# A change to a kernel

A Trainium2 kernel in raw Bass. Each change is traced through the code before it is run; then its result is given, and at the end why.

## The inputs

From the reference program:

~~~python
kernel_name = 'mk_sandwich_d1_jaxref_r8_0ef9d7'
~~~

The reference program's inputs, by name, type and shape:

~~~text
L0_attn_x: float32 [4, 1024, 128]
L0_attn_Wq: float32 [128, 128]
L0_attn_bq: float32 [128]
L0_attn_Wk: float32 [128, 32]
L0_attn_bk: float32 [32]
L0_attn_Wv: float32 [128, 32]
L0_attn_bv: float32 [32]
L0_attn_ln_g: float32 [128]
L0_attn_ln_b: float32 [128]
L0_attn_Wo: float32 [128, 128]
L0_attn_bo: float32 [128]
L0_ffn_Wq: float32 [128, 128]
L0_ffn_bq: float32 [128]
L0_ffn_Wk: float32 [128, 128]
L0_ffn_bk: float32 [128]
L0_ffn_Wv: float32 [128, 128]
L0_ffn_bv: float32 [128]
L0_ffn_Wo: float32 [128, 128]
L0_ffn_bo: float32 [128]
L0_ffn_gW: float32 [128, 8]
L0_ffn_gb: float32 [8]
L0_ffn_W1: float32 [8, 128, 256]
L0_ffn_b1: float32 [8, 256]
L0_ffn_W2: float32 [8, 256, 128]
L0_ffn_b2: float32 [8, 128]
L0_ffn_ln1_g: float32 [128]
L0_ffn_ln1_b: float32 [128]
L0_ffn_ln2_g: float32 [128]
L0_ffn_ln2_b: float32 [128]
~~~

## The kernel

This version passes the check below. Parts that the changes do not touch are left out, as marked.

~~~python
import concourse.bass as bass
from concourse import mybir
from contextlib import ExitStack
FP32 = mybir.dt.float32
BF16 = mybir.dt.bfloat16
ALU = mybir.AluOpType
ACT = mybir.ActivationFunctionType
AX = mybir.AxisListType
B, N, D = 4, 1024, 128
P = 128
H, HD = 16, 8
E, FF = 8, 256
NT = N // P
HG = 4
UNITS = B * H // HG
UPB = H // HG
CH = 512
NC = N // CH
# ... lines 19 to 21 left out
ROWS = NB * HD
MROWS = 3
VW = H * (HD + 1)
VPAD = VW + 24
SCALE = float(HD) ** -0.5
EPS = 1e-5
# ... lines 28 to 68 stand in the diff
        done = {}
        t = self.prep(0, -LEAD - OPENING, False)
        done[0] = t
        t = self.prep(1, -LEAD + 1)
        t = self.prep(2, t)
# ... lines 74 to 85 left out
        end = 0
        for b in range(B):
            end = self.experts(b, end)
        self.end = max(self.side) + 1
# ... lines 90 to 92 left out
    def put(self, piece, t, heavy=True):
        if heavy:
            while self.load.get(t, 0) >= (1 if t < LAST - LEAD else 2):
                t += 1
            self.load[t] = self.load.get(t, 0) + 1
        self.side.setdefault(t, []).append(piece)
# ... lines 99 to 107 stand in the diff
        t = self.put(("prep", j, "k", 0), t + 1)
        t = self.put(("prep", j, "k", 1), t + 1)
        self.put(("prep", j, "second"), t + gap(3), False)
        t = self.put(("prep", j, "v", 0), t + 1)
        t = self.put(("prep", j, "v", 1), t + 1)
        return self.put(("prep", j, "store"), t + gap(4), False)
    def outputs(self, kind, b, t):
        self.put((kind, b, "oload"), t, False)
        t = self.put((kind, b, "l"), t + 2)
        t = self.put((kind, b, "o", 0), t + 1)
# ... lines 118 to 134 stand in the diff
        self.put(("moe", b, "top"), t + 3, False)
        return self.put(("moe", b, "wt"), t + 6)
    def experts(self, b, t):
        t = max(t, self.step[("moe", b, "ft")] + 2)
        pieces = []
        for m in range(NC * E + 1):
# ... lines 141 to 147 left out
        for piece in pieces:
# ... lines 149 to 167 left out
scalar_no, vector_no, ln_no, HOME, HELD = {}, {}, {}, {}, {}
SCALAR_PIECES = {"xt": 2, "q": 1, "k": 1, "yt": 2, "ft": 2, "H": 1}
VECTOR_PIECES = {"v", "l", "o", "w", "lg", "wt", "b", "S"}
MAKING = {"xt": 1.0, "yt": 1.0, "ft": 1.0, "q": 1.0, "k": 1.0, "H": 1.0, "v": 1.0, "w": 1.0, "b": 1.0, "S": 1.0,
          "l": 0.1, "o": 0.5, "lg": 0.6, "wt": 0.1, "max": 0.1}
READING = {"xt": 1.0, "yt": 1.0, "ft": 1.0, "q": 1.4, "k": 1.4, "H": 0.7, "v": 0.7, "w": 0.7, "b": 0.7, "S": 0.7,
# ... lines 174 to 176 left out
class Banks:
# ... lines 178 to 181 left out
    def product(self, piece, reader, count, making, reading):
        no = scalar_no if reader == "scalar" else vector_no
        no[piece] = len(no)
        runs = [range(k, k + count) for k in range(POOL_BANKS - count + 1)]
        first = min(runs, key=lambda run: (max(self.free[k] for k in run), sum(self.free[k] for k in run)))
        if piece[0] == "T":
            any_two = sorted(sorted(range(POOL_BANKS), key=lambda k: (self.free[k], k))[:count])
            at = [max(self.clock["PE"], max(self.free[k] for k in of) + HANDOVER) for of in (first, any_two)]
            if at[1] + APART < at[0]:
                first = any_two
                reading += APART
        start = max([self.clock["PE"]] + [self.free[k] + HANDOVER for k in first])
        self.clock["PE"] = start + making
        self.clock[reader] = max(self.clock[reader], self.clock["PE"] + HANDOVER) + reading
        HELD[piece] = [self.holder[k] for k in first if self.holder[k] is not None]
        HOME[piece] = list(first)
        for k in first:
# ... lines 199 to 219 stand in the diff
        stage_ = piece_[2]
        if stage_ in SCALAR_PIECES:
            banks.product(piece_, "scalar", SCALAR_PIECES[stage_], MAKING[stage_], READING[stage_])
        elif stage_ in VECTOR_PIECES:
            banks.product(piece_, "vector", 1, MAKING[stage_], READING[stage_])
        elif stage_.startswith("ln"):
            ln_no[piece_] = len(ln_no)
            banks.work("vector", 2.3 if len(piece_) == 3 else 1.2)
# ... lines 228 to 237 stand in the diff
             wq2, bq2, wk2, bk2, wv2, bv2, wo2, bo2, gw, gb, w1, b1, w2, b2,
             l1g, l1b, l2g, l2b, out_d):
    ctx = ExitStack()
    def sb(name, shape, dt=FP32):
        return ctx.enter_context(nc.sbuf_tensor(name, shape, dt))
    def dram(name, shape, dt):
        return nc.dram_tensor(name, shape, dt, kind="Internal").ap()
    def sem(name):
        return ctx.enter_context(nc.semaphore(name))
    with ctx:
# ... lines 248 to 254 stand in the diff
        wo_s = [sb(f"wo{a}", [P, D]) for a in range(2)]
        bq_s = [sb(f"bq{a}", [P, 1]) for a in range(2)]
        bqs_s = [sb(f"bqs{a}", [P, 1]) for a in range(2)]
        bk_s = [sb(f"bk{a}", [P, 1]) for a in range(2)]
# ... lines 259 to 273 left out
        X = sb("X", [P, B, N])
        XH = sb("XH", [P, B, N])
        xT = sb("xT", [P, N])
        qk = [sb(f"{name}f", [P, N]) for name in "qk"]
        parts = [[sb(f"part{t}{j}", [P, N], BF16) for j in range(3)] for t in range(2)]
        vsb = [sb(f"vsb{k}", [P, NT, VPAD]) for k in range(VRING)]
        QB = [sb(f"Q{k}", [P, 2, N], BF16) for k in range(QRING)]
# ... lines 281 to 290 stand in the diff
        xTm = [sb(f"xTm{k}", [P, N]) for k in range(2)]
        hT = [sb(f"hT{k}", [P, 2, CH]) for k in range(2)]
        lg, ge = sb("lg", [P, NT, E]), sb("ge", [P, NT, E])
        wt = [sb(f"wt{k}", [P, NT, E]) for k in range(2)]
# ... lines 295 to 298 left out
        nmean, rstd, dif, var = (sb(name, [P, NT]) for name in ("nmean", "rstd", "dif", "var"))
        PS = ctx.enter_context(nc.psum_tensor("PS", [P, 8, CH], FP32))
        x_loaded = [sem(f"x{b}_loaded") for b in range(B)]
        weights_loaded = [sem(f"weights{a}_loaded") for a in range(2)]
        const_ready, halves_ready, const_dve = sem("const_ready"), sem("halves_ready"), sem("const_dve")
        cleared, ones_ready, biases_ready = sem("cleared"), sem("ones_ready"), sem("biases_ready")
        scalar_ready, scalar_taken = sem("scalar_ready"), sem("scalar_taken")
        vector_ready, vector_taken = sem("vector_ready"), sem("vector_taken")
# ... lines 307 to 313 stand in the diff
        rest_ready, second_ready, parts_ready = sem("rest_ready"), sem("second_ready"), sem("parts_ready")
        stats_ready, norm_done, xhb_ready = sem("stats_ready"), sem("norm_done"), sem("xhb_ready")
        shifted, exp_ready, wt_ready = sem("shifted"), sem("exp_ready"), sem("wt_ready")
        dve_chain, pool_chain = sem("dve_chain"), sem("pool_chain")
        block = ctx.enter_context(nc.Block())
        reached = {}
        def wait(eng, signal, value):
            if value > reached.get((id(eng), id(signal)), 0):
                reached[(id(eng), id(signal))] = value
                eng.wait_ge(signal, value)
        class Chain:
            def __init__(self, eng, counts):
                self.eng, self.counts, self.n = eng, counts, 0
            def link(self, ins):
                self.n += 1
                ins.then_inc(self.counts, 1)
                self.eng.wait_ge(self.counts, self.n)
# ... lines 331 to 356 left out
        def pair(piece):
            return PS[:, HOME[piece][0]:HOME[piece][1] + 1, :]
        def halves(x):
            return x[:, :].rearrange("p (c n) -> p c n", c=2)
        def spread(x):
            return x.rearrange("p (t d) -> p t d", d=D)
        def each(v, n):
# ... lines 364 to 377 stand in the diff
                    wait(pe, scalar_taken if reader == "scalar" else vector_taken, no + 1)
                return HOME[piece]
            def new_narrow(piece):
                return PS[:, new_banks(piece)[0], :]
            def transposes(of, src):
                for t in range(NT):
# ... lines 384 to 416 stand in the diff
                for hp in range(2):
                    rows = slice(64 * hp, 64 * hp + ROWS + MROWS)
                    ins = nc.tensor.matmul(PS[:, of[hp], o:CH], k[rows, g, kt * P:(kt + 1) * P],
                                           q[rows, g, c * CH + o:(c + 1) * CH],
                                           start=True, stop=not diagonal)
                if diagonal:
                    for part in (lower, upper):
                        for hp in range(2):
                            rows = slice(64 * hp, 64 * hp + 64)
                            ins = nc.tensor.matmul(PS[:, of[hp], o:o + P], part[rows, 0, :],
# ... lines 427 to 438 stand in the diff
                    pe.wait_ge(acc_copied, ENDED[t - 1])
                for h in range(HG):
                    head = HG * gr + h
# ... lines 442 to 448 stand in the diff
                a, b = PREPS[j]
                if stage == "xt":
                    if j == 0:
                        pe.wait_ge(const_ready, 3)
                    wait(pe, norm_done, ln_no[("prep", j, "ln")] + 1)
                    transposes(new_banks(piece), XH[:, b, :]).then_inc(scalar_ready, 1)
                elif stage in ("q", "k"):
                    c = piece[3]
                    wait(pe, weights_loaded[a], LOADED[a])
                    wait(pe, scalar_taken, scalar_no[("prep", j, "xt")] + 1)
# ... lines 459 to 461 left out
                elif stage == "v":
# ... lines 463 to 468 left out
                    ins.then_inc(vector_ready, 1)
            def outputs(piece):
                kind, b, stage = piece[:3]
                a = 0 if kind == "out" else 1
                if stage == "l":
                    pe.wait_ge(o_loaded, 32 * (OUTS.index((a, b)) + 1))
                    nc.tensor.transpose(new_narrow(piece)[:, 0:H * NT], L[:, :], ident[:, :]
                                        ).then_inc(vector_ready, 1)
                elif stage == "o":
# ... lines 478 to 481 left out
                    ins.then_inc(vector_ready, 1)
                elif stage == "yt":
                    if kind == "out":
                        wait(pe, norm_done, ln_no[("out", b, "ln1")] + 1)
                    else:
                        wait(pe, vector_taken, vector_no[("moe", b, "o", 1)] + 1)
                    transposes(new_banks(piece), Y).then_inc(scalar_ready, 1)
                elif stage == "w":
# ... lines 490 to 496 left out
                    ins.then_inc(vector_ready, 1)
            def experts(piece):
                _, b, stage = piece[:3]
                if stage == "ft":
                    wait(pe, norm_done, ln_no[("moe", b, "ln4")] + 1)
                    transposes(new_banks(piece), XF).then_inc(scalar_ready, 1)
                elif stage == "lg":
                    wait(pe, scalar_taken, scalar_no[("moe", b, "ft")] + 1)
# ... lines 505 to 508 left out
                    ins.then_inc(vector_ready, 1)
                elif stage == "wt":
                    pe.wait_ge(wt_ready, b + 1)
                    nc.tensor.transpose(new_narrow(piece)[0:NT * E, 0:P],
                                        wt[b % 2][:, :, :].rearrange("p t e -> p (t e)"), ident[:, :]
                                        ).then_inc(vector_ready, 1)
                elif stage == "b":
                    c = piece[3]
                    wait(pe, vector_taken, vector_no[("moe", b, "wt")] + 1)
                    nc.tensor.matmul(new_narrow(piece)[:, :], wT[:, :],
                                     b2_s[:, 4 * c:4 * c + 4, :].rearrange("k t d -> k (t d)"),
                                     start=True, stop=True).then_inc(vector_ready, 1)
# ... lines 521 to 526 left out
                elif stage == "S":
                    m, half = piece[3:]
                    e = m % E
                    wait(pe, scalar_taken, scalar_no[("moe", b, "H", m, 1)] + 1)
                    bank = new_narrow(piece)
                    for t in range(2):
                        tt = 2 * half + t
                        for f in range(2):
                            ins = nc.tensor.matmul(bank[:, t * D:(t + 1) * D], hT[m % 2][:, f, tt * P:(tt + 1) * P],
# ... lines 536 to 544 stand in the diff
                if rows:
                    row_pair(t, 0)
                if -1 <= t < LAST - 1:
                    scores(t + 1, 0)
                for piece in side(t):
                    if piece[0] == "prep":
# ... lines 551 to 560 left out
        def dve_program(dve):
            V = nc.vector
            ch = Chain(dve, dve_chain)
            def taken(piece):
                dve.wait_ge(vector_taken, vector_no[piece] + 1)
# ... lines 566 to 592 stand in the diff
                for t in tiles:
                    ins = V.bn_stats(bnst[no % 2][:, t, :], src[:, t * D:(t + 1) * D])
                ins.then_inc(stats_ready, 1)
            def project(piece):
                _, j, stage = piece[:3]
                a, b = PREPS[j]
                if stage == "ln":
                    if a == 0:
                        dve.wait_ge(x_loaded[b], 16)
                    else:
                        wait(dve, norm_done, ln_no[("out", b, "ln2")] + 1)
                    stats(piece, X[:, b, :], range(NT))
                elif stage == "v":
                    c = piece[3]
                    if j >= VRING and c == 0:
                        pa, pb = PREPS[j - VRING]
                        wait(dve, pv_done, batch_end(pa, pb))
# ... lines 610 to 612 left out
                    V.tensor_tensor(
# ... lines 614 to 616 left out
                        ALU.add).then_inc(vector_taken, 1)
            def outputs(piece):
                kind, b, stage = piece[:3]
                a = 0 if kind == "out" else 1
                if stage == "l":
                    bank = ready(piece)
                    V.reciprocal(rl[:, :, :].rearrange("p t h -> p h t"),
                                 bank[:, 0:H * NT].rearrange("p (h t) -> p h t", t=NT)
                                 ).then_inc(vector_taken, 1)
                elif stage == "o":
                    c = piece[3]
                    n = OUTS.index((a, b))
                    if n and OUTS[n - 1][0] == 0:
                        wait(dve, norm_done, ln_no[("out", OUTS[n - 1][1], "ln2")] + 1)
                    taken((kind, b, "l"))
                    bank = ready(piece)
                    V.tensor_tensor(
# ... lines 634 to 636 left out
                        ALU.mult).then_inc(vector_taken, 1)
# ... lines 638 to 656 left out
            def experts(piece):
                _, b, stage = piece[:3]
# ... lines 659 to 689 left out
                elif stage == "wt":
                    bank = ready(piece)
                    V.tensor_copy(wT[:, :], bank[0:NT * E, 0:P]).then_inc(vector_taken, 1)
                elif stage == "b":
# ... lines 694 to 697 left out
                    V.tensor_tensor(acc[:, of_tiles(c)], bank, XF[:, of_tiles(c)], ALU.add).then_inc(vector_taken, 1)
                elif stage == "S":
                    m, half = piece[3:]
# ... lines 701 to 703 left out
                    for t in range(2):
                        tt = 4 * c + 2 * half + t
                        y = acc[:, tt * D:(tt + 1) * D]
                        ins = V.scalar_tensor_tensor(y, bank[:, t * D:(t + 1) * D], wt[b % 2][:, tt, e:e + 1], y,
                                                     ALU.mult, ALU.add)
                    ins.then_inc(vector_taken, 1)
                elif stage in ("ln5", "ln6"):
                    c = piece[3]
                    if stage == "ln5":
                        taken(("moe", b, "S", E * c + E - 1, 1))
                    else:
# ... lines 715 to 734 stand in the diff
                    else:
# ... lines 736 to 753 stand in the diff
                lo, hi = HOME[("T", t, g)]
                to = PR[t % PRING]
                if hi == lo + 1:
                    A.activation(to[:, 2 * g:2 * g + 2, o:CH], PS[:, lo:hi + 1, o:CH], ACT.Exp).then_inc(scalar_taken, 1)
                else:
                    A.activation(to[:, 2 * g, o:CH], PS[:, lo, o:CH], ACT.Exp)
                    A.activation(to[:, 2 * g + 1, o:CH], PS[:, hi, o:CH], ACT.Exp).then_inc(scalar_taken, 1)
# ... lines 761 to 769 stand in the diff
                if stage == "xt":
                    if j:
                        wait(act, vector_ready, vector_no[("prep", j - 1, "v", 1)] + 1)
                    A.copy(halves(xT), ready(piece)).then_inc(scalar_taken, 1)
                elif stage in ("q", "k"):
# ... lines 775 to 779 left out
                    half = slice(c * CH, (c + 1) * CH)
# ... lines 781 to 785 left out
                elif stage == "second":
                    for i in range(2):
                        act.wait_ge(rest_ready, 4 * j + 2 * i + 2)
                        A.copy(parts[i][1][:, :], qk[i][:, :]).then_inc(second_ready, 1)
            def others(piece):
                kind, b, stage = piece[:3]
                a = 0 if kind == "out" else 1
                if stage == "yt":
                    n = OUTS.index((a, b))
                    if n:
                        pa, pb = OUTS[n - 1]
                        wait(act, vector_ready, vector_no[(("out", "moe")[pa], pb, "w", 1)] + 1)
# ... lines 798 to 804 left out
                    else:
                        A.copy(halves(feat), bank).then_inc(scalar_taken, 1)
                elif stage == "ft":
                    if b > 1:
                        wait(act, scalar_ready, scalar_no[("moe", b - 2, "H", NC * E - 1, 1)] + 1)
                    A.copy(halves(xTm[b % 2]), ready(piece)).then_inc(scalar_taken, 1)
                elif stage == "ge":
                    act.wait_ge(shifted, b + 1)
                    A.activation(ge[:, :, :], lg[:, :, :], ACT.Exp).then_inc(exp_ready, 1)
                elif stage == "H":
                    m, f = piece[3:]
                    old = ("moe", b, "S", m - 2, 1) if m > 1 else ("moe", b - 1, "S", NC * E - 2 + m, 1)
                    if old[1] >= 0:
                        wait(act, vector_ready, vector_no[old] + 1)
                    A.activation(hT[m % 2][:, f, :], ready(piece), ACT.Relu, bias=b1_s[:, m % E, f:f + 1]
                                 ).then_inc(scalar_taken, 1)
            for t in range(FIRST, END + 1):
                if 0 <= t < LAST:
                    exps(t, 0)
                for piece in side(t - 1):
                    if piece[0] == "prep":
                        project(piece)
                    else:
# ... lines 828 to 853 stand in the diff
                G.tensor_tensor(dif[:, of], mean_e, mean_o, ALU.subtract)
                ch.link(G.tensor_tensor(var[:, of], sq_e, sq_o, ALU.add))
                G.tensor_tensor(dif[:, of], dif[:, of], dif[:, of], ALU.mult)
                G.tensor_scalar(nmean[:, of], nmean[:, of], -0.5, 0.0, ALU.mult, ALU.add)
                ch.link(G.tensor_scalar(var[:, of], var[:, of], 1.0 / D, EPS, ALU.mult, ALU.add))
# ... lines 859 to 868 left out
            def project(piece):
                _, j, stage = piece[:3]
                a, b = PREPS[j]
                if stage == "ln":
                    if a == 1:
                        wait(pool, scalar_ready, scalar_no[("prep", PREPS.index((0, b)), "xt")] + 1)
                    normalise(piece, XH[:, b, :], X[:, b, :], range(NT)).then_inc(norm_done, 1)
                elif stage in ("q", "k"):
                    i, c = "qk".index(stage), piece[3]
                    half = slice(c * CH, (c + 1) * CH)
# ... lines 879 to 886 left out
                elif stage == "v" and piece[3] == 1 and a == 1:
                    wait(pool, weights_loaded[1], LOADED[1])
                    wait(pool, scalar_ready, scalar_no[("prep", j, "xt")] + 1)
                    G.tensor_tensor(spread(XH[:, b, :]), spread(XH[:, b, :]), each(bo_s[1], NT), ALU.add
                                    ).then_inc(xhb_ready, 1)
            def others(piece):
                kind, b, stage = piece[:3]
                if stage == "ln1":
                    normalise(piece, Y, Y, range(NT)).then_inc(norm_done, 1)
                elif stage == "ln2":
                    ch.link(normalise(piece, Y, Y, range(NT)))
                    G.tensor_tensor(X[:, b, :], X[:, b, :], Y[:, :], ALU.add).then_inc(norm_done, 1)
                elif stage == "ln4":
                    ch.link(normalise(piece, XF, XF, range(NT)))
                    gain(XF[:, :], l1g_s, l1b_s, NT).then_inc(norm_done, 1)
                elif stage == "ln5":
                    c = piece[3]
                    ch.link(normalise(piece, acc, acc, range(4 * c, 4 * c + 4)))
                    gain(acc[:, of_tiles(c)], l2g_s, l2b_s, 4).then_inc(norm_done, 1)
                elif stage == "ln6":
                    c = piece[3]
                    ch.link(normalise(piece, acc, acc, range(4 * c, 4 * c + 4)))
                    G.tensor_tensor(acc[:, of_tiles(c)], acc[:, of_tiles(c)], X[:, b, of_tiles(c)], ALU.add
                                    ).then_inc(norm_done, 1)
# ... lines 911 to 913 left out
            G.memset(whole[:, :, :], 0.0).then_inc(const_ready, 1)
# ... lines 915 to 924 left out
            G.tensor_copy(identb[:, :], ident[:, :]).then_inc(const_ready, 1)
            done = {}
            for t in range(FIRST, END):
                for piece in side(t):
# ... lines 929 to 932 left out
                    if piece == ("prep", 0, "ln"):
# ... lines 934 to 937 left out
                        G.memset(before_e[:, :, :], 0.0).then_inc(const_dve, 1)
                        pool.wait_ge(const_dve, 1)
                        for e in range(1, E):
                            ins = G.memset(before_e[:, e, 0:e], 1.0)
                        ins.then_inc(const_dve, 1)
                        for a in range(2):
# ... lines 944 to 952 stand in the diff
                k = u % QRING
# ... lines 954 to 984 stand in the diff
                    sp.wait_ge(parts_ready, 2 * j + i + 1)
                    view = st.rearrange("(b u) j c d n -> b c (u j) d n", u=UPB)[b]
                    for c in range(NB):
                        sp.dma_start(view[c], parts[i][which[c]][:, :]).then_inc(parts_stored, 16)
# ... lines 989 to 996 stand in the diff
                view = o_st[a].rearrange("(b u) j r n -> b (u j) r n", u=UPB)[b]
                sp.dma_start(oT[:, :], view[:, 0:HD, :]).then_inc(o_loaded, 16)
                sp.dma_start(L[:, :], view[:, HD, :].rearrange("h (t p) -> h t p", p=P)).then_inc(o_loaded, 16)
            def store_result(b, c):
                sp.wait_ge(norm_done, ln_no[("moe", b, "ln6", c)] + 1)
                sp.dma_start(out_view[b][:, 4 * c:4 * c + 4, :], spread(acc[:, of_tiles(c)])
                             ).then_inc(out_stored[c], 16)
            sp.dma_start(spread(X[:, 0, :]), x_view[0]).then_inc(x_loaded[0], 16)
            for dst, src in loads[0]:
                sp.dma_start(dst, src, allow_slow_non_contiguous=True).then_inc(weights_loaded[0], 16)
            for dst, src in loads[1][:2]:
                sp.dma_start(dst, src, allow_slow_non_contiguous=True).then_inc(weights_loaded[1], 16)
            sp.wait_ge(const_ready, 2)
            for part, of in ((lower, slice(0, 64)), (upper, slice(64, P))):
                for half in range(2):
                    sp.dma_start(part[64 * half:64 * half + 64, :, :], whole[of, :, :]).then_inc(halves_ready, 16)
# ... lines 1013 to 1026 stand in the diff
                    elif piece[2] == "oload":
                        load_outputs(piece[0], piece[1])
# ... lines 1029 to 1035 stand in the diff
                if t == -LEAD:
                    sp.wait_ge(biases_ready, 1)
                    for dst, src in loads[1][2:]:
                        sp.dma_start(dst, src, allow_slow_non_contiguous=True).then_inc(weights_loaded[1], 16)
            for c in range(NC):
                sp.wait_ge(out_stored[c], 16 * B)
        @block.sync
        def _(sp):
            sp_program(sp)
        @block.vector
        def _(dve):
            dve_program(dve)
        @block.scalar
        def _(act):
            act_program(act)
        @block.gpsimd
        def _(pool):
            pool_program(pool)
        @block.tensor
        def _(pe):
# ... lines 1056 to 1073 left out
~~~

## The check

Each version is built for the chip and then run in the instruction-level simulator with its race detector on. The run must end, and the outputs must be finite and agree with the reference within bounds. A version can fail by a data race, a semaphore race, a deadlock, NaN or inf, wrong values, a read of memory that it has not written, or a refusal by the build. The simulator fills memory that was never written with NaN and refuses most reads of bytes that still belong to an earlier tile.

## Change 1, to the kernel above

~~~diff
--- before.py
+++ after.py
@@ -28,41 +28,50 @@
 NEG = -1e30
 AC = 7
 POOL_BANKS = 7
-LEAD = 22
+LEAD = 14
+MX = NT // NC * 4 * MROWS
 QRING, VRING, PRING = 4, 3, 3
 OPENING = 14
 ORDER = [(a, b, g) for a, b, gs in
-         ((0, 0, range(4)), (0, 1, range(4)), (0, 2, range(3)), (1, 0, range(4)), (0, 2, range(3, 4)),
+         ((0, 0, range(4)), (0, 1, range(4)), (0, 2, range(1)), (1, 0, range(4)), (0, 2, range(1, 4)),
           (1, 1, range(4)), (0, 3, range(4)), (1, 2, range(4)), (1, 3, range(4))) for g in gs]
 PREPS = [(0, 0), (0, 1), (0, 2), (1, 0), (1, 1), (0, 3), (1, 2), (1, 3)]
 OUTS = [(0, 0), (0, 1), (1, 0), (0, 2), (1, 1), (0, 3), (1, 2), (1, 3)]
-def steps_of(a):
-    return [(c, kt) for c in range(NC) for kt in range(NT) if a == 1 or kt * P < (c + 1) * CH]
-def rows_of(a):
+SUBS = [(u, c) for u in range(len(ORDER)) for c in range(NC)]
+SUB_NO = {sub: w for w, sub in enumerate(SUBS)}
+def key_tiles(a, c):
+    return range(4 * (c + 1) if a == 0 else NT)
+def rows_of(a, c):
     out = []
-    for qt in range(NT):
+    for qt in range(4 * c, 4 * c + 4):
         for half in range(NC):
             width = min(CH, (qt + 1) * P - half * CH) if a == 0 else CH
             if width > 0:
                 out += [(qt, half, width, g, hp) for g in range(2) for hp in range(2)]
     return out
-STEPS = [steps_of(a) for a in range(2)]
-ROWSOF = [rows_of(a) for a in range(2)]
+KEYS = [[key_tiles(a, c) for c in range(NC)] for a in range(2)]
+ROWSOF = [[rows_of(a, c) for c in range(NC)] for a in range(2)]
 BASE = []
 AT = []
-for u_, (a_, _, _) in enumerate(ORDER):
+for w_, (u_, c_) in enumerate(SUBS):
     BASE.append(len(AT))
-    AT += [(u_, s_) for s_ in range(len(STEPS[a_]))]
+    AT += [(w_, s_) for s_ in KEYS[ORDER[u_][0]][c_]]
 LAST = len(AT)
-ROWS_END = [BASE[u] + len(STEPS[ORDER[u][0]]) - 1 - LEAD for u in range(len(ORDER))]
 UNIT_NO = {unit: u for u, unit in enumerate(ORDER)}
+def steps_in(w):
+    u, c = SUBS[w]
+    return len(KEYS[ORDER[u][0]][c])
+def one_half(w):
+    u, c = SUBS[w]
+    return ORDER[u][0] == 0 and c == 0
+ROWS_END = [BASE[w] + steps_in(w) - 1 - LEAD for w in range(len(SUBS))]
+def unit_base(u):
+    return BASE[SUB_NO[(u, 0)]]
+def unit_end(u):
+    w = SUB_NO[(u, NC - 1)]
+    return BASE[w] + steps_in(w)
 def batch_end(a, b):
-    u = UNIT_NO[(a, b, UPB - 1)]
-    return BASE[u] + len(STEPS[a])
-def batch_base(a, b):
-    return BASE[UNIT_NO[(a, b, 0)]]
-def parity(u):
-    return sum(ORDER[v][0] == ORDER[u][0] for v in range(u)) % 2
+    return unit_end(UNIT_NO[(a, b, UPB - 1)])
 class Schedule:
     def __init__(self):
         self.side, self.load, self.step = {}, {}, {}
@@ -99,9 +108,13 @@
         self.step[piece] = t
         self.rank[piece] = len(self.rank)
         return t
+    def norm(self, piece, t):
+        while any(end in (t + 1, t + 2) for end in ROWS_END):
+            t += 1
+        return self.put(piece, t, False)
     def prep(self, j, t, apart=True):
         gap = lambda k: k if apart else 1
-        self.put(("prep", j, "ln"), t, False)
+        t = self.norm(("prep", j, "ln"), t)
         t = self.put(("prep", j, "xt"), t + gap(4))
         t = self.put(("prep", j, "q", 0), t + gap(2))
         t = self.put(("prep", j, "q", 1), t + 1)
@@ -118,17 +131,17 @@
         return self.put((kind, b, "o", 1), t + 1)
     def out(self, b, t):
         t = self.outputs("out", b, t)
-        self.put(("out", b, "ln1"), t, False)
+        t = self.norm(("out", b, "ln1"), t)
         t = self.put(("out", b, "yt"), t + 4)
         t = self.put(("out", b, "w", 0), t + 2)
         t = self.put(("out", b, "w", 1), t + 1)
-        return self.put(("out", b, "ln2"), t, False)
+        return self.norm(("out", b, "ln2"), t)
     def front(self, b, t):
         t = self.outputs("moe", b, t)
         t = self.put(("moe", b, "yt"), t + 2)
         t = self.put(("moe", b, "w", 0), t + 2)
         t = self.put(("moe", b, "w", 1), t + 1)
-        self.put(("moe", b, "ln4"), t, False)
+        t = self.norm(("moe", b, "ln4"), t)
         t = self.put(("moe", b, "ft"), t + 6)
         t = self.put(("moe", b, "lg"), t + 2)
         self.put(("moe", b, "ge"), t + 1, False)
@@ -199,21 +212,24 @@
             self.free[k], self.holder[k] = self.clock[reader], (reader, no[piece])
     def work(self, engine, cost):
         self.clock[engine] += cost
+def first_query(w, kt):
+    u, c = SUBS[w]
+    return max(0, kt * P - c * CH) if ORDER[u][0] == 0 else 0
 def width_of(t):
-    u, s = AT[t]
-    a = ORDER[u][0]
-    c, kt = STEPS[a][s]
-    return CH - (max(0, kt * P - c * CH) if a == 0 else 0)
+    return CH - first_query(*AT[t])
+def rows_at(w):
+    u, c = SUBS[w]
+    return ROWSOF[ORDER[u][0]][c]
 banks = Banks()
 for t_ in range(FIRST, END):
-    for u_ in range(len(ORDER)):
-        if ROWS_END[u_] + 2 == t_:
-            banks.product(("max", u_), "vector", 1, MAKING["max"], READING["max"])
+    for w_ in range(len(SUBS)):
+        if ROWS_END[w_] + 2 == t_:
+            banks.product(("max", w_), "vector", 1, MAKING["max"], READING["max"])
     if -LEAD <= t_ < LAST - LEAD:
-        u_, s_ = AT[t_ + LEAD]
+        w_, s_ = AT[t_ + LEAD]
         for r_ in range(0, 2):
-            width_ = ROWSOF[ORDER[u_][0]][4 * s_ + r_][2] / CH
-            banks.product(("row", u_, 4 * s_ + r_), "vector", 1, 0.11 * width_, 0.1 + 0.53 * width_)
+            width_ = rows_at(w_)[4 * s_ + r_][2] / CH
+            banks.product(("row", w_, 4 * s_ + r_), "vector", 1, 0.11 * width_, 0.1 + 0.53 * width_)
     if -1 <= t_ < LAST - 1:
         banks.product(("T", t_ + 1, 0), "scalar", 2, 0.25 * width_of(t_ + 1) / CH, 0.2 + 0.73 * width_of(t_ + 1) / CH)
     for piece_ in side(t_):
@@ -228,10 +244,10 @@
     if -1 <= t_ < LAST - 1:
         banks.product(("T", t_ + 1, 1), "scalar", 2, 0.25 * width_of(t_ + 1) / CH, 0.2 + 0.73 * width_of(t_ + 1) / CH)
     if -LEAD <= t_ < LAST - LEAD:
-        u_, s_ = AT[t_ + LEAD]
+        w_, s_ = AT[t_ + LEAD]
         for r_ in range(2, 4):
-            width_ = ROWSOF[ORDER[u_][0]][4 * s_ + r_][2] / CH
-            banks.product(("row", u_, 4 * s_ + r_), "vector", 1, 0.11 * width_, 0.1 + 0.53 * width_)
+            width_ = rows_at(w_)[4 * s_ + r_][2] / CH
+            banks.product(("row", w_, 4 * s_ + r_), "vector", 1, 0.11 * width_, 0.1 + 0.53 * width_)
     if 1 <= t_ <= LAST:
         banks.work("PE", 1.0 * width_of(t_ - 1) / CH)
 def sandwich(nc, x_d, wq1, bq1, wk1, bk1, wv1, bv1, lng1, lnb1, wo1, bo1,
@@ -248,7 +264,7 @@
         q_st = [dram(f"q_st{a}", (UNITS, HG, NB, HD, N), BF16) for a in range(2)]
         k_st = [dram(f"k_st{a}", (UNITS, HG, NB, HD, N), BF16) for a in range(2)]
         o_st = [dram(f"o_st{a}", (UNITS, HG, HD + 1, N), FP32) for a in range(2)]
-        m_st = dram("m_st", (len(ORDER), NT, 2, MROWS, 2, P), BF16)
+        m_st = dram("m_st", (len(SUBS), 2, MROWS, 2, NT // NC, P), BF16)
         wq_s = [sb(f"wq{a}", [P, D]) for a in range(2)]
         wk_s = [sb(f"wk{a}", [P, D]) for a in range(2)]
         wv_s = [sb(f"wv{a}", [P, D]) for a in range(2)]
@@ -281,10 +297,10 @@
         KB = [sb(f"K{k}", [P, 2, N], BF16) for k in range(QRING)]
         PR = [sb(f"PR{k}", [P, HG, CH]) for k in range(PRING)]
         OS = [sb(f"OS{c}", [P, CH]) for c in range(NC)]
-        mx = [[sb(f"mx{a}{k}", [P, NT, 4, 2]) for k in range(2)] for a in range(2)]
-        nm, nm2 = [sb(f"nm{k}", [P, NT * 4]) for k in range(2)], sb("nm2", [P, NT * 4])
-        mparts = [sb(f"mparts{k}", [P, NT, 2, MROWS, 2], BF16) for k in range(2)]
-        mrow = sb("mrow", [NT * 4 * MROWS, P], BF16)
+        mx = [sb(f"mx{k}", [P, NT // NC, 4, 2]) for k in range(2)]
+        nm, nm2 = [sb(f"nm{k}", [P, NT // NC, 4]) for k in range(2)], sb("nm2", [P, NT // NC, 4])
+        mparts = [sb(f"mparts{k}", [P, 2, MROWS, 2, NT // NC], BF16) for k in range(2)]
+        mrow = sb("mrow", [MX, P], BF16)
         oT, L, rl = sb("oT", [P, N]), sb("L", [H * NT, P]), sb("rl", [P, NT, H])
         Y, feat = sb("Y", [P, N]), sb("feat", [P, N])
         XF, acc = sb("XF", [P, N]), sb("acc", [P, N])
@@ -307,7 +323,7 @@
         pv_done, acc_copied = sem("pv_done"), sem("acc_copied")
         max_merged = sem("max_merged")
         max_split, max_stored = sem("max_split"), sem("max_stored")
-        max_loaded = [sem(f"max_loaded{k}") for k in range(QRING)]
+        max_loaded = [sem(f"max_loaded{k}") for k in range(QRING * NC)]
         qk_loaded = [sem(f"qk_loaded{k}") for k in range(QRING)]
         o_stored = [sem(f"o_stored{c}") for c in range(NC)]
         o_loaded, parts_stored, out_stored = sem("o_loaded"), sem("parts_stored"), [sem(f"out_stored{c}") for c in range(NC)]
@@ -364,14 +380,12 @@
             return v[:, :].rearrange("p (a d) -> p a d", a=1).to_broadcast([P, n, D])
         def of_tiles(n):
             return slice(n * NT // NC * D, (n + 1) * NT // NC * D)
-        def off(a, c, kt):
-            return max(0, kt * P - c * CH) if a == 0 else 0
-        def chunk_end(u, s):
-            steps = STEPS[ORDER[u][0]]
-            return s == len(steps) - 1 or steps[s + 1][0] != steps[s][0]
-        def chunks_ended(t):
-            return sum(chunk_end(*AT[i]) for i in range(t + 1))
-        ENDED = [chunks_ended(t) for t in range(LAST)]
+        def part_end(t):
+            w, s = AT[t]
+            return s == steps_in(w) - 1
+        ENDED = [AT[t][0] + part_end(t) for t in range(LAST)]
+        def os_stored(w, k):
+            return 64 * ((w + 2 - k) // 2)
         def pe_program(pe):
             def new_banks(piece):
                 for reader, no in HELD[piece]:
@@ -384,33 +398,32 @@
                     ins = nc.tensor.transpose(PS[:, of[t // 4], (t % 4) * P:(t % 4 + 1) * P],
                                               src[:, t * P:(t + 1) * P], ident[:, :])
                 return ins
-            def maxima(u):
-                pe.wait_ge(max_split, u + 1)
-                bank = new_narrow(("max", u)).bitcast(BF16)
-                nc.tensor.transpose(bank[0:NT * 4 * MROWS, 0:P],
-                                    mparts[u % 2][:, :, :, :, :].rearrange("p t r m g -> p (t r m g)"),
+            def maxima(w):
+                pe.wait_ge(max_split, w + 1)
+                bank = new_narrow(("max", w)).bitcast(BF16)
+                nc.tensor.transpose(bank[0:MX, 0:P], mparts[w % 2][:, :, :, :, :].rearrange("p r m g t -> p (r m g t)"),
                                     identb[:, :]).then_inc(vector_ready, 1)
             def row_pair(t, first):
-                u, s = AT[t + LEAD]
-                a = ORDER[u][0]
+                w, s = AT[t + LEAD]
+                u = SUBS[w][0]
                 r = 4 * s + first
-                qt, half, width, g, _ = ROWSOF[a][r]
+                qt, half, width, g, _ = rows_at(w)[r]
                 if r == 0:
-                    pe.wait_ge(qk_loaded[u % QRING], 64 * (u // QRING + 1))
+                    wait(pe, qk_loaded[u % QRING], 64 * (u // QRING + 1))
                 q, k = QB[u % QRING], KB[u % QRING]
                 for hp in range(2):
                     rows = slice(64 * hp, 64 * hp + ROWS)
-                    bank = new_narrow(("row", u, r + hp))
+                    bank = new_narrow(("row", w, r + hp))
                     nc.tensor.matmul(bank[:, 0:width], q[rows, g, qt * P:(qt + 1) * P],
                                      k[rows, g, half * CH:half * CH + width],
                                      start=True, stop=True).then_inc(vector_ready, 1)
             def scores(t, g):
-                u, s = AT[t]
+                w, kt = AT[t]
+                u, c = SUBS[w]
                 a = ORDER[u][0]
-                c, kt = STEPS[a][s]
-                o = off(a, c, kt)
-                if s == 0 and g == 0:
-                    pe.wait_ge(max_loaded[u % QRING], 32 * (u // QRING + 1))
+                o = first_query(w, kt)
+                if kt == 0 and g == 0:
+                    pe.wait_ge(max_loaded[w % (QRING * NC)], 32 * (w // (QRING * NC) + 1))
                 of = new_banks(("T", t, g))
                 diagonal = a == 0 and kt // 4 == c
                 q, k = QB[u % QRING], KB[u % QRING]
@@ -427,12 +440,11 @@
                                                    part[rows, 1, :], start=False, stop=part is upper)
                 ins.then_inc(scalar_ready, 1)
             def values(t):
-                u, s = AT[t]
-                a, b, gr = ORDER[u]
+                w, kt = AT[t]
+                a, b, gr = ORDER[SUBS[w][0]]
                 j = PREPS.index((a, b))
-                c, kt = STEPS[a][s]
-                o = off(a, c, kt)
-                if s == 0:
+                o = first_query(w, kt)
+                if kt == 0:
                     wait(pe, vector_taken, vector_no[("prep", j, "v", 1)] + 1)
                 wait(pe, scalar_taken, scalar_no[("T", t, 1)] + 1)
                 if kt == 0 and t:
@@ -442,7 +454,7 @@
                     ins = nc.tensor.matmul(PS[32 * h:32 * h + 32, AC, o:CH],
                                            vsb[j % VRING][:, kt, 9 * head:9 * head + 32],
                                            PR[t % PRING][:, h, o:CH],
-                                           start=kt == 0, stop=chunk_end(u, s), skip_group_check=True)
+                                           start=kt == 0, stop=part_end(t), skip_group_check=True)
                 ins.then_inc(pv_done, 1)
             def project(piece):
                 kind, j, stage = piece[:3]
@@ -536,9 +548,9 @@
                                                    w2_s[:, e, f, :], start=f == 0, stop=f == 1)
                     ins.then_inc(vector_ready, 1)
             for t in range(FIRST, END):
-                for u in range(len(ORDER)):
-                    if ROWS_END[u] + 2 == t:
-                        maxima(u)
+                for w in range(len(SUBS)):
+                    if ROWS_END[w] + 2 == t:
+                        maxima(w)
                 rows = -LEAD <= t < LAST - LEAD
                 if t == -LEAD:
                     pe.wait_ge(halves_ready, 64)
@@ -566,27 +578,37 @@
             def ready(piece):
                 dve.wait_ge(vector_ready, vector_no[piece] + 1)
                 return narrow(piece)
-            def maxima(u):
-                wait(dve, max_stored, 16 * u)
-                bank = ready(("max", u)).bitcast(BF16)
-                V.tensor_copy(mrow[:, :], bank[0:NT * 4 * MROWS, 0:P]).then_inc(vector_taken, 1)
-            def row_max(u, r):
+            def maxima(w):
+                wait(dve, max_stored, 16 * w)
+                bank = ready(("max", w)).bitcast(BF16)
+                V.tensor_copy(mrow[:, :], bank[0:MX, 0:P]).then_inc(vector_taken, 1)
+            def row_max(w, r):
+                u, c = SUBS[w]
                 a = ORDER[u][0]
-                qt, half, width, g, hp = ROWSOF[a][r]
-                bank = ready(("row", u, r))
-                top = mx[a][parity(u)][:, qt, 2 * hp + g, half:half + 1]
+                rows = rows_at(w)
+                qt, half, width, g, hp = rows[r]
+                if r == 0 or (not one_half(w) and r == len(rows) - 1):
+                    wait(dve, max_split, w - 1)
+                bank = ready(("row", w, r))
+                if one_half(w):
+                    top = nm[w % 2][:, qt - 4 * c, 2 * hp + g:2 * hp + g + 1]
+                else:
+                    top = mx[w % 2][:, qt - 4 * c, 2 * hp + g, half:half + 1]
                 if a == 0 and qt // 4 == half:
-                    no = vector_no[("row", u, r)]
+                    no = vector_no[("row", w, r)]
                     wait(dve, vector_taken, no - 1)
                     V.tensor_tensor_reduce(masked[no % 2][:, 0:width], bank[:, 0:width], causal[:, CH - width:CH], -1.0, 3e38,
                                            ALU.add, ALU.min, top).then_inc(vector_taken, 1)
                 else:
                     V.tensor_reduce(top, bank[:, 0:width], AX.X, ALU.max, negate=True).then_inc(vector_taken, 1)
-                if r == len(ROWSOF[a]) - 1:
-                    taken(("row", u, r))
-                    wait(dve, max_split, u - 1)
-                    V.tensor_reduce(nm[u % 2][:, :], mx[a][parity(u)][:, :, :, :].rearrange("p t h k -> p (t h) k"),
-                                    AX.X, ALU.min).then_inc(max_merged, 1)
+                if r == len(rows) - 1:
+                    taken(("row", w, r))
+                    if one_half(w):
+                        dve.sem_inc(max_merged, 1)
+                    else:
+                        V.tensor_reduce(nm[w % 2][:, :, :].rearrange("p t h -> p (t h)"),
+                                        mx[w % 2][:, :, :, :].rearrange("p t h k -> p (t h) k"),
+                                        AX.X, ALU.min).then_inc(max_merged, 1)
             def stats(piece, src, tiles):
                 no = ln_no[piece]
                 wait(dve, norm_done, no - 1)
@@ -715,20 +737,17 @@
                         wait(dve, norm_done, ln_no[("moe", b, "ln5", c)] + 1)
                     stats(piece, acc, range(4 * c, 4 * c + 4))
             dve.wait_ge(const_ready, 2)
-            for k in range(2):
-                for a in range(2):
-                    V.memset(mx[a][k][:, :, :, :], 3e38)
             for buf in KB:
                 ins = V.memset(buf[:, :, :], 1.0)
             ins.then_inc(cleared, 1)
             for t in range(FIRST, END):
-                for u in range(len(ORDER)):
-                    if ROWS_END[u] + 2 == t:
-                        maxima(u)
+                for w in range(len(SUBS)):
+                    if ROWS_END[w] + 2 == t:
+                        maxima(w)
                 if -LEAD <= t < LAST - LEAD:
-                    u, s = AT[t + LEAD]
+                    w, s = AT[t + LEAD]
                     for r in range(0, 2):
-                        row_max(u, 4 * s + r)
+                        row_max(w, 4 * s + r)
                 for piece in side(t):
                     if piece[0] == "prep":
                         project(piece)
@@ -736,18 +755,16 @@
                         outputs(piece)
                         experts(piece)
                 if -LEAD <= t < LAST - LEAD:
-                    u, s = AT[t + LEAD]
+                    w, s = AT[t + LEAD]
                     for r in range(2, 4):
-                        row_max(u, 4 * s + r)
+                        row_max(w, 4 * s + r)
         def act_program(act):
             A = nc.scalar
             def ready(piece):
                 act.wait_ge(scalar_ready, scalar_no[piece] + 1)
                 return narrow(piece) if len(HOME[piece]) == 1 else pair(piece)
             def exps(t, g):
-                u, s = AT[t]
-                a = ORDER[u][0]
-                o = off(a, *STEPS[a][s])
+                o = first_query(*AT[t])
                 if g == 0:
                     wait(act, pv_done, t - PRING + 1)
                 ready(("T", t, g))
@@ -761,9 +778,10 @@
             def copy_outputs(t):
                 n = ENDED[t]
                 act.wait_ge(pv_done, t + 1)
-                c = (n - 1) % NC
-                wait(act, o_stored[c], 64 * ((n - 1) // NC))
-                A.copy(OS[c][:, :], PS[:, AC, :]).then_inc(acc_copied, 1)
+                k = (n - 1) % 2
+                if n > 2:
+                    wait(act, o_stored[k], os_stored(n - 3, k))
+                A.copy(OS[k][:, :], PS[:, AC, :]).then_inc(acc_copied, 1)
             def project(piece):
                 _, j, stage = piece[:3]
                 a, b = PREPS[j]
@@ -828,26 +846,27 @@
                         others(piece)
                 if 0 <= t < LAST:
                     exps(t, 1)
-                if 2 <= t <= LAST + 1 and chunk_end(*AT[t - 2]):
+                if 2 <= t <= LAST + 1 and part_end(t - 2):
                     copy_outputs(t - 2)
         def pool_program(pool):
             G = nc.gpsimd
             ch = Chain(pool, pool_chain)
-            def split(u):
-                k = u % 2
-                pool.wait_ge(max_merged, u + 1)
-                if u >= 2:
-                    wait(pool, vector_ready, vector_no[("max", u - 2)] + 1)
+            def split(w):
+                k = w % 2
+                pool.wait_ge(max_merged, w + 1)
+                if w >= 2:
+                    wait(pool, vector_ready, vector_no[("max", w - 2)] + 1)
                 m4 = mparts[k]
-                f = nm[k][:, :].rearrange("p (t r g) -> p t r g", r=2, g=2)
-                f2 = nm2[:, :].rearrange("p (t r g) -> p t r g", r=2, g=2)
-                ch.link(G.tensor_copy(m4[:, :, :, 0, :], f))
-                ch.link(G.tensor_tensor(f2, f, m4[:, :, :, 0, :], ALU.subtract))
-                ch.link(G.tensor_copy(m4[:, :, :, 1, :], f2))
-                G.tensor_tensor(m4[:, :, :, 2, :], f2, m4[:, :, :, 1, :], ALU.subtract).then_inc(max_split, 1)
+                f = nm[k][:, :, :].rearrange("p t (r g) -> p r g t", r=2)
+                f2 = nm2[:, :, :].rearrange("p t (r g) -> p r g t", r=2)
+                ch.link(G.tensor_copy(m4[:, :, 0, :, :], f))
+                ch.link(G.tensor_tensor(f2, f, m4[:, :, 0, :, :], ALU.subtract))
+                ch.link(G.tensor_copy(m4[:, :, 1, :, :], f2))
+                G.tensor_tensor(m4[:, :, 2, :, :], f2, m4[:, :, 1, :, :], ALU.subtract).then_inc(max_split, 1)
             def normalise(piece, dst, src, tiles):
                 no = ln_no[piece]
                 pool.wait_ge(stats_ready, no + 1)
+                wait(pool, norm_done, no)
                 st, of = bnst[no % 2], slice(tiles.start, tiles.stop)
                 mean_e, sq_e, mean_o, sq_o = (st[:, of, k] for k in (1, 2, 4, 5))
                 G.tensor_tensor(nmean[:, of], mean_e, mean_o, ALU.add)
@@ -944,9 +963,9 @@
                             wait(pool, weights_loaded[a], LOADED[a] if a == 0 else 16 * 2)
                             G.tensor_scalar(bqs_s[a][:, :], bq_s[a][:, :], SCALE, 0.0, ALU.mult, ALU.add
                                             ).then_inc(biases_ready, 1)
-                for u in range(len(ORDER)):
-                    if ROWS_END[u] == t:
-                        split(u)
+                for w in range(len(SUBS)):
+                    if ROWS_END[w] == t:
+                        split(w)
         def sp_program(sp):
             def load_qk(u):
                 a, b, g = ORDER[u]
@@ -954,31 +973,31 @@
                 j = PREPS.index((a, b))
                 wait(sp, parts_stored, 16 * 2 * NB * (j + 1))
                 if u >= QRING:
-                    wait(sp, pv_done, BASE[u - QRING + 1])
+                    wait(sp, pv_done, unit_end(u - QRING))
                 for st, dst in ((q_st[a], QB[k]), (k_st[a], KB[k])):
                     for hp in range(2):
                         sp.dma_start(dst[64 * hp:64 * hp + ROWS, :, :],
                                      st.rearrange("u (g r) c d n -> u r (c d) g n", r=2)[UPB * b + g][hp]
                                      ).then_inc(qk_loaded[k], 16)
-            def store_max(u):
-                sp.wait_ge(vector_taken, vector_no[("max", u)] + 1)
-                sp.dma_start(m_st[u].rearrange("t r m g q -> (t r m g) q"), mrow[:, :]).then_inc(max_stored, 16)
-            def load_max(u):
+            def store_max(w):
+                sp.wait_ge(vector_taken, vector_no[("max", w)] + 1)
+                sp.dma_start(m_st[w].rearrange("r m g t q -> (r m g t) q"), mrow[:, :]).then_inc(max_stored, 16)
+            def load_max(w):
+                u, c = SUBS[w]
                 k = u % QRING
-                sp.wait_ge(max_stored, 16 * (u + 1))
+                sp.wait_ge(max_stored, 16 * (w + 1))
                 for hp in range(2):
                     rows = slice(64 * hp + ROWS, 64 * hp + ROWS + MROWS)
-                    sp.dma_start(QB[k][rows, :, :].rearrange("m g (t q) -> m g t q", q=P),
-                                 m_st[u][:, hp].rearrange("t m g q -> m g t q")).then_inc(max_loaded[k], 16)
+                    sp.dma_start(QB[k][rows, :, c * CH:(c + 1) * CH], m_st[w][hp].rearrange("m g t q -> m g (t q)")
+                                 ).then_inc(max_loaded[w % (QRING * NC)], 16)
             def store_outputs(t):
-                n = ENDED[t]
-                u = AT[t][0]
+                w = AT[t][0]
+                u, c = SUBS[w]
                 a, b, g = ORDER[u]
-                c = (n - 1) % NC
-                sp.wait_ge(acc_copied, n)
+                sp.wait_ge(acc_copied, w + 1)
                 for h in range(HG):
-                    sp.dma_start(o_st[a][UPB * b + g][h, :, c * CH:(c + 1) * CH], OS[c][32 * h:32 * h + HD + 1, :]
-                                 ).then_inc(o_stored[c], 16)
+                    sp.dma_start(o_st[a][UPB * b + g][h, :, c * CH:(c + 1) * CH], OS[w % 2][32 * h:32 * h + HD + 1, :]
+                                 ).then_inc(o_stored[w % 2], 16)
             def store_parts(j):
                 a, b = PREPS[j]
                 for i, (st, which) in enumerate(((q_st[a], QPARTS), (k_st[a], KPARTS))):
@@ -989,8 +1008,8 @@
             def load_outputs(kind, b):
                 a = 0 if kind == "out" else 1
                 n = OUTS.index((a, b))
-                for c in range(NC):
-                    sp.wait_ge(o_stored[c], 64 * (UNIT_NO[(a, b, UPB - 1)] + 1))
+                for k in range(2):
+                    sp.wait_ge(o_stored[k], os_stored(SUB_NO[(UNIT_NO[(a, b, UPB - 1)], NC - 1)], k))
                 if n:
                     pa, pb = OUTS[n - 1]
                     wait(sp, vector_ready, vector_no[(("out", "moe")[pa], pb, "o", 1)] + 1)
@@ -1013,14 +1032,14 @@
             for b in range(1, B):
                 sp.dma_start(spread(X[:, b, :]), x_view[b]).then_inc(x_loaded[b], 16)
             for t in range(FIRST, END + 4):
-                for u in range(len(ORDER)):
-                    if ROWS_END[u] + 2 == t:
-                        store_max(u)
-                if 3 <= t <= LAST + 2 and chunk_end(*AT[t - 3]):
+                for w in range(len(SUBS)):
+                    if ROWS_END[w] + 2 == t:
+                        store_max(w)
+                if 3 <= t <= LAST + 2 and part_end(t - 3):
                     store_outputs(t - 3)
-                for u in range(len(ORDER)):
-                    if ROWS_END[u] + 3 == t:
-                        load_max(u)
+                for w in range(len(SUBS)):
+                    if ROWS_END[w] + 3 == t:
+                        load_max(w)
                 for piece in side(t):
                     if piece[2] == "store":
                         store_parts(piece[1])
@@ -1029,7 +1048,7 @@
                     elif piece[2] == "put":
                         store_result(piece[1], piece[3])
                 for u in range(len(ORDER)):
-                    if max(BASE[u] - LEAD - 5, -LEAD - 1) == t:
+                    if max(unit_base(u) - LEAD - 5, -LEAD - 1) == t:
                         if u == 0:
                             sp.wait_ge(cleared, 1)
                         load_qk(u)
~~~

### Trace

1. The diff in order.
- Constants: `LEAD` 22 to 14, new `MX`, a new `ORDER`. Units split into sub-units `SUBS` (u, c). `KEYS`, `ROWSOF`, `BASE`, `AT`, `ROWS_END` go per sub-unit.
- `Schedule.norm` delays norms away from row ends.
- Bank model: "max", "row" and widths keyed by w.
- Buffers: `m_st`, `mx`, `nm`, `nm2`, `mparts` and `mrow` are halved; `max_loaded` has 8 semaphores.
- `off`, `chunk_end` become `first_query`, `part_end`; `os_stored` is new.
- PE: `maxima`, `row_pair`, `scores`, `values`.
- DVE: `maxima` and `row_max`; the `mx` memset goes.
- ACT: `exps`, `copy_outputs`.
- Pool: `split`, and `normalise` with an added wait.
- SP: `load_qk`, `store_max`, `load_max`, `store_outputs`, `load_outputs`.

2. Do row counts fit the steps? Type 0, c=0: qt 0..3, half 1 has width (qt+1)*128-512 <= 0, so 4*4 = 16 rows in 4 steps. Type 0, c=1: 4*2*4 = 32 rows in 8 steps. Type 1: 32 rows in 8 steps for each c. With four rows per step, `4 * s + r` covers exactly the list, and `s` equals `kt`, since every key range starts at 0. Counts agree.

3. Are all minima written now that `V.memset(mx...)` is gone? Sub-unit 0 is `one_half`: each of 16 rows writes `nm[0][:, qt, 2*hp+g]`, 16 distinct columns. Sub-unit 1 writes `mx[1][:, qt-4, 2*hp+g, half]` for both halves, 32 entries. Type 1 does likewise, with qt-4 for c=1 and qt for c=0. The merge reads [P,16,2] and writes 16. No unwritten entry is read.

4. Can a row overwrite `nm` or `mx` too early? For w=2 (one_half), r=0 waits `max_split` >= 1, so split(0), the reader of `nm[0]`, is complete. For w=3, r=0 needs split(1), which itself waited for `max_merged` >= 2, so the merge of `mx[1]` is complete. For the last w=63 it is `max_split` >= 62, split(61). Both rings close at `wait(dve, max_split, w - 1)`.

5. Does `dve.sem_inc(max_merged, 1)` fire before the data? `taken(("row", w, r))` first waits for `vector_taken` of the last row. The Trainium skill's PSUM page warns that a sequencer increment does not wait for engine completion; here the wait supplies it. Rows all increment `vector_taken` and ScalarE/VectorE queues are strict FIFO, so reaching that count covers all 16. The merge of w-1 precedes those rows in the same FIFO, so its increment precedes too. Whether the builder offers this method on the engine is not shown by another line.

6. Layout of the maxima. `nm` index is t*4 + 2hp + g, and `"p t (r g) -> p r g t"` gives r=hp. `mparts` is (r, m, g, t): 2*3*2*4 = 48 = `MX`. The transpose writes 48 partitions of 128 bf16. `mrow` goes to `m_st[w]` as (r m g t) q. `load_max` takes `m_st[w][hp]` as [3, 2, 512] into `QB[k][rows, :, c*512:(c+1)*512]`, also [3,2,512]. The tile t lands at query tile 4c+t. `scores` reads `q[rows, g, c*CH+o:(c+1)*CH]`, precisely that half. Pool patterns have three free dims as before. Values match.

7. Semaphore `max_loaded[w % 8]`: w=0 expects 32, w=8 expects 64, w=63 expects 32*8 = 256; two DMAs of 16 each per use. Slot w%8 is 2*(u%4)+c. The DMA for w=8 comes after `load_qk(4)`, which waits `pv_done` >= unit_end(0) = 12, so scores of w=0 and 1 are done. Ordered.

8. `mparts` and `mrow`: split(w) waits for PE's transpose of w-2; DVE `maxima(w)` waits `max_stored` >= 16w, so the store of w-1 has landed; SP reads `m_st[w]` after 16(w+1). No later store can fill that count, since each store needs a DVE copy that waited for the previous one.

9. Timing of a short sub-unit. w=0: rows at -14..-11, ROWS_END -11, split -11, maxima -9, load -8, scores issued at -1. w=2 (BASE 12, 4 steps): ROWS_END 1, maxima 3, load 4, needed at 11. An 8-step w=1: BASE 4, ROWS_END -3, load 0, scores at 3. Each producer sits earlier in the program order than its consumer. PE at -9 waits for pool's work at -11, which needs DVE's at -11. No cycle.

10. Outputs: `os_stored(w, k)` at w=0 gives 64 and 0; w=1 gives 64, 64; w=2 gives 128, 64. `copy_outputs` for w=2 waits `os_stored(0,0)` = 64, freeing `OS[0]`. Stores of w+2 cannot begin before stores of w are complete, because the ACT copy waits for them. `ENDED[t-1]` at kt=0 equals w, so the accumulator bank is copied before reuse. `load_outputs` takes both parities up to the batch's last sub-unit. Correct.

11. Could the new `ORDER` deadlock SP, with `load_qk` before the `store` it needs? (0,0) ends at 48. (1,0) is now units 9..12, base 9*12 = 108, loaded at 108-19 = 89: 41 steps. The old order had the tightest such case at (1,3): base 384, LEAD 22, load 357, (0,3) ending at 320: 37 steps. That is now 45. The chain out plus prep is about 11 + 15 steps plus queueing and norm shifts. The placement lines of the schedule are left out, so the exact fit cannot be formed; the margin looks sufficient.

12. V ring with the new order: j=3 waits for (0,0), end 48; j=5 waits for (0,2), whose end is 108+64+36 = 208, the same as before; j=6 waits for (1,0), end 172, earlier than the old 196. No new constraint shows.

13. `wait(pool, norm_done, no)` in `normalise`: for no=0 nothing; for no=5 it needs five earlier norms. Each ln branch increments exactly once, and `ln_no` follows the side order that pool follows. The previous norm is earlier in the queue, so it is no self-block, and it orders reuse of `nmean`, `dif`, `var`. `norm` returns the moved step, and its callers take it, so dependants move along. The prep-1 norm goes from -13 to -11 because ROWS_END[0] = -11.

14. Bank model versus programs: "max" first, then rows 0..1, T 0, side pieces, T 1, rows 2..3, the same sequence as PE and DVE. `wait` on `qk_loaded` at every r==0 drops the repeat for c=1, whose count was already reached.

15. Forecast: the riskiest new access is pool's split reading `nm` written directly by rows, closed by `taken` before `sem_inc` and by the `max_split` wait at r == 0. Remaining doubt is a deadlock from the unseen placement lines, and then how the builder takes the bare increment. A pass is expected.

Verdict before the run: it passes the check (chance of passing: 79 in 100).

### Result

The version passed the check.

## Why change 1 passed

A near version failed with a data race:

~~~text
RaceCondition: Single-core race (core 0)
WRITE(nmean) without proper synchronization with prior op READ(nmean) which is Pool instruction #661, but this WRITE is only synchronized with Pool instructions through #660.
Prior Instruction I-10968 :  PL TensorScalarPtr wait:S[pool_chain]>=287 out=[dt.float32@XH_set+3072:[[4096, 128], [1, 128]]] in=[dt.float32@X_set+3072:[[4096, 128], [1, 128]], dt.float32@nmean_set:[[8, 128], [1, 1]], dt.float32@rstd_set:[[8, 128], [1, 1]]] op0=AluOpType.add reverse0=False op1=AluOpType.mult reverse1=False apply_transpose=False is_tensor_scalar_addr=False is_scalar_tensor_tensor=False is_tensor_tensor_scan=False negate_second_output=False 
[cut]
~~~

From that version to this one:

~~~diff
--- before.py
+++ after.py
@@ -867,4 +867,5 @@
                 no = ln_no[piece]
                 pool.wait_ge(stats_ready, no + 1)
+                wait(pool, norm_done, no)
                 st, of = bnst[no % 2], slice(tiles.start, tiles.stop)
                 mean_e, sq_e, mean_o, sq_o = (st[:, of, k] for k in (1, 2, 4, 5))
~~~

The easiest break was reuse of Pool's statistics scratch. `normalise` begins by writing `nmean`, and the previous call's last instructions read it. `pool.wait_ge(stats_ready, no + 1)` does not cover them: DVE's `stats` waits only for `norm_done` >= `no - 1`, so by itself it vouches for norms up to `no - 2`. `wait(pool, norm_done, no)` adds norm `no - 1`.

The near version lacks exactly that line. Its message names a WRITE of `nmean` against the READ in Pool instruction #661, a `TensorScalarPtr` from `X_set+3072` to `XH_set+3072`: batch 3, tile 0 of a prep "ln". The write was ordered only through #660. That norm ends with `.then_inc(norm_done, 1)` and no `ch.link`, so something later has to cover it, for instance a wait on `norm_done`, a wait on another engine's signal that itself follows `norm_done`, or a later chained Pool instruction. The message, cut as shown, does not print the writer; likely it is the next norm's first `tensor_tensor`.

The kernel before the change lacks the line too and passed. Likely its schedule put a chained instruction such as one of `split`'s, or another wait, between such norms; the deciding placement lines are left out.

The rule, an explicit wait between these two Pool instructions, comes from the message. The Trainium skill's GPSIMD page warns about reading partitions another core wrote. Here both operands span all 128 partitions, so each core meets only its own; harm on a chip is not shown.

The trace in hindsight. The forecast was right. Step 13 decided it: it says the wait "orders reuse of `nmean`, `dif`, `var`", and the near version's message confirms it for `nmean`. It did not say that `stats_ready` alone leaves norm `no - 1` uncovered, and step 15 ranked `nm` and `sem_inc` as riskier.

One statement in step 1 is false: not all the listed buffers are halved. `m_st` keeps its total size, since it has twice the entries at half the size each, and `mx` shrinks to a quarter, from four buffers to two of half the size. Nothing later rests on it. Recounted: 64 sub-units, `MX` 48, `ROWS_END[0]` -11, the prep-1 norm at -11, 41 steps before `load_qk` of (1,0), and 37 becoming 45 for (1,3).

The pass settles two doubts in the simulator: that the builder accepts `dve.sem_inc(max_merged, 1)` (step 5) and that the new `ORDER` does not deadlock (step 11, which rested on left-out placement lines and called the margin sufficient without a full count).

To carry over. When a change to the schedule moves Pool pieces that share scratch, check that each first write of the scratch waits for the previous piece's last read. Work out which piece a handshake through another engine really covers; here it lagged by one.
